# A change to a kernel

A Trainium2 kernel in raw Bass. Each change is traced through the code before it is run; then its result is given, and at the end why.

## The inputs

From the reference program:

~~~python
kernel_name = 'mk_conv_preact_d2_conv_nchw256_c097e9'
~~~

The reference program's inputs, by name, type and shape:

~~~text
x: float32 [4, 256, 64, 64]
L0_conv_cfc: float32 [256, 2]
L0_conv_theta_w: float32 [128, 256]
L0_conv_theta_b: float32 [128]
L0_conv_phi_w: float32 [128, 256]
L0_conv_phi_b: float32 [128]
L0_conv_g_w: float32 [128, 256]
L0_conv_g_b: float32 [128]
L0_conv_out_w: float32 [256, 128]
L0_conv_out_b: float32 [256]
L1_conv_w_qkv: float32 [768, 256]
L1_conv_w_out: float32 [256, 256]
L1_conv_b_out: float32 [256]
L1_conv_g: float32 [256]
~~~

## The kernel

This version passes the check below. Parts that the changes do not touch are left out, as marked.

~~~python
from contextlib import ExitStack
import concourse.bass as bass
from concourse import mybir
ALU = mybir.AluOpType
ACT = mybir.ActivationFunctionType
F32 = mybir.dt.float32
F32R = mybir.dt.float32r
AX = mybir.AxisListType
P = 128
N, C, L = 4, 256, 4096
KT = C // P
CH = C // 2
CK = 512
NCK = L // CK
QT = CK // P
NQ = 4
QW = L // NQ
JQ = QW // P
JT = L // P
GROUPS = 32
GC = C // GROUPS
STATS_AT=((1,1),(1,3))
EPS_GN = 1e-5
EPS_STD = 1e-5
EPS_LN = 1e-5
HEADS, DH = 8, 32
C_CFC0, C_CFC1, C_THB, C_PHB, C_GB, C_OUTB, C_BOUT, C_LNG = 0, 2, 4, 5, 6, 7, 9, 11
N_PAR = 13
def nonlocal_block(nc, x, par, wth, wph, wg, wout, x1):
    ctx = ExitStack()
    with ctx:
        def sb(name, shape, dt=F32):
            return ctx.enter_context(nc.sbuf_tensor(name, shape, dt))
        def sem(name):
            return ctx.enter_context(nc.semaphore(name))
        probs = sb("probs", [P, QT * NQ, QW])
        phi_h = sb("phi_h", [P, L], F32R)
        phi_l = sb("phi_l", [P, L], F32R)
        gT_h = sb("gT_h", [P, JT, P], F32R)
        gT_l = sb("gT_l", [P, JT, P], F32R)
        xs = sb("xs", [P, KT, L])
        pT_h = sb("pT_h", [P, 4, CK], F32R)
        pT_l = sb("pT_l", [P, 4, CK], F32R)
# ... lines 44 to 57 left out
        grp = sb("grp", [P, P])
        tick = sb("tick", [P, 3])
        bst = sb("bst", [P, KT, NCK, 6])
        mv = sb("mv", [P, KT, 2])
        me = sb("me", [P, 2, KT])
        gs = sb("gs", [P, 2, KT])
        sm = sb("sm", [P, 12, KT])
        ab = sb("ab", [P, 3, KT])
        mx = sb("mx", [P, QT, NQ])
        nm = sb("nm", [P, QT])
        den = sb("den", [P, 2, QT, NQ])
        dsum = sb("dsum", [P, 2, QT])
        psA = ctx.enter_context(nc.psum_tensor("psA", [P, 2, 2 * CK], F32))
        psT = ctx.enter_context(nc.psum_tensor("psT", [P, 3, CK], F32))
        psO = ctx.enter_context(nc.psum_tensor("psO", [P, CK], F32))
# ... lines 73 to 82 left out
        root = sem("root")
        ab_ready = sem("ab_ready")
        s0_ready = sem("s0_ready")
        s1_ready = sem("s1_ready")
        sq_ready = sem("sq_ready")
        res_ready = sem("res_ready")
# ... lines 89 to 95 left out
        scored = sem("scored")
        a_used = sem("a_used")
        negmax = sem("negmax")
        exped = sem("exped")
        t_ready = sem("t_ready")
        t_used = sem("t_used")
        pTh_ready = sem("pTh_ready")
        th_mm = sem("th_mm")
        thh_ready = sem("thh_ready")
        thl_ready = sem("thl_ready")
        out_mm = sem("out_mm")
        sums = sem("sums")
        dg_ready = sem("dg_ready")
        rb_ready = sem("rb_ready")
        pv_done = sem("pv_done")
        A_BLOCK = QT * NQ + 2
        A_IMG = NCK + NCK * A_BLOCK + 2
        def a_idx(n, b, t, c):
            return n * A_IMG + NCK + b * A_BLOCK + t * NQ + c
        def a_tail(n, b):
            return n * A_IMG + NCK + (b + 1) * A_BLOCK + (QT * NQ if not isinstance(b, int) or b < NCK - 1 else 0)
        T_STAGE = JT + 1
        T_IMG = NCK * T_STAGE
        T_INV = JT
        assert T_STAGE % 3 == 0
        def t_base(n, b):
            return n * T_IMG + b * T_STAGE
        def used(uses):
            return uses + 3
        def out_tile(k, has_th):
            return psA[:, 1, k * CK:(k + 1) * CK] if has_th else psA[:, k, 0:CK]
        def cell(par, t, q):
            return probs[:, (t * NQ + q) if par == 0 else (q * NQ + t), :]
        x_v = x.rearrange("n (k p) l -> n p k l", p=P)
        x1_v = x1.rearrange("n (k p) l -> n p k l", p=P)
        block = ctx.enter_context(nc.Block())
        @block.sync
        def _(sp):
            for dst, src in ((wth_s[:], wth.rearrange("(k p) o -> p k o", p=P)),
                             (wph_s[:], wph.rearrange("(k p) o -> p k o", p=P)),
                             (wg_s[:], wg.rearrange("(k p) o -> p k o", p=P)),
                             (wout_s[:], wout[:, :]), (pr[:], par[:, :])):
                sp.dma_start(dst, src).then_inc(w_loaded, 16)
            def stage(n, b, has_th):
                sp.wait_ge(res_free, 16 * (n * NCK + b + 1))
                sp.dma_start(res[:], x_v[n, :, :, bass.ds(b * CK, CK)]).then_inc(res_loaded, 16)
                if has_th:
                    sp.wait_ge(th_mm, n * NCK + b + 2)
                    sp.dma_start(sq[:], x_v[n, :, :, bass.ds((b + 2) * CK, CK)]).then_inc(sq_loaded, 16)
                sp.wait_ge(a_used, a_tail(n, b) + 2)
                sp.dma_start(x1_v[n, :, :, bass.ds(b * CK, CK)], res[:]).then_inc(res_free, 16)
            def load_x(n):
                for k in range(KT):
                    sp.dma_start(xs[:, k, :], x_v[n, :, k, :]).then_inc(x_loaded, 16)
            def image(n, last):
                sp.dma_start(sq[:], x_v[n, :, :, 0:CK]).then_inc(sq_loaded, 16)
                sp.wait_ge(th_mm, n * NCK + 1)
                sp.dma_start(sq[:], x_v[n, :, :, CK:2 * CK]).then_inc(sq_loaded, 16)
                sp.wait_ge(phi_mm, (n + 1) * NCK)
                if last:
                    sp.sem_inc(x_loaded, 16 * KT)
                else:
                    load_x(n + 1)
                with sp.Fori(0, (NCK - 2) // 2) as pair:
                    for e in range(2):
                        stage(n, pair * 2 + e, True)
                stage(n, NCK - 2, False)
                stage(n, NCK - 1, False)
            load_x(0)
            with sp.Fori(0, N - 1) as n:
                image(n, False)
            image(N - 1, True)
            sp.wait_ge(res_free, 16 * (N * NCK + 1))
        @block.gpsimd
        def _(pool):
            pool.memset(ident[:], 0.0).then_inc(const_step, 1)
            pool.memset(ones[:], 1.0).then_inc(consts, 1)
            pool.memset(tick[:, 0:1], 0.0).then_inc(res_free, 16)
            pool.memset(tick[:, 1:3], 0.0).then_inc(t_used, 3)
            pool.memset(grp[:], 1.0 / GC).then_inc(const_step, 1)
            pool.wait_ge(const_step, 2)
            pool.affine_select(out=ident[:], in_=ident[:], compare_op=ALU.not_equal, fill=1.0, base=0,
                               pattern=[[-1, P]], channel_multiplier=1).then_inc(consts, 1)
            gv = grp[:].rearrange("p (a c) -> p a c", c=GC)
            pool.affine_select(out=gv, in_=gv, compare_op=ALU.is_ge, fill=0.0, base=0,
                               pattern=[[-GC, P // GC], [0, GC]], channel_multiplier=1).then_inc(const_step, 1)
            pool.wait_ge(const_step, 3)
            pool.affine_select(out=gv, in_=gv, compare_op=ALU.is_ge, fill=0.0, base=GC - 1,
                               pattern=[[GC, P // GC], [0, GC]], channel_multiplier=-1).then_inc(consts, 1)
            def carry(i):
                pool.tensor_tensor(tick[:, i:i + 1], ab[:, 0, 0:1], ab[:, 0, 0:1], ALU.add)
            def s_block(n, b):
                pool.wait_ge(sq_loaded, 16 * (n * NCK + b + 1))
                carry(0)
                for k in range(KT):
                    ins = pool.tensor_scalar(sq[:, k, :], sq[:, k, :], ab[:, 0, k:k + 1], ab[:, 1, k:k + 1],
                                             ALU.mult, ALU.add)
                ins.then_inc(sq_ready, 1)
            def stage(n, b, has_th):
                pool.wait_ge(res_loaded, 16 * (n * NCK + b + 1))
                carry(2)
                for k in range(KT):
                    ins = pool.tensor_scalar(res[:, k, :], res[:, k, :], ab[:, 2, k:k + 1], ab[:, 1, k:k + 1],
                                             ALU.mult, ALU.add)
                ins.then_inc(res_ready, 1)
                if has_th:
                    s_block(n, b + 2)
            with pool.Fori(0, N) as n:
                pool.wait_ge(ab_ready, n + 1)
                s_block(n, 0)
                s_block(n, 1)
# ... lines 207 to 212 left out
        def _(pe):
            pe.wait_ge(consts, 3)
            pe.wait_ge(w_loaded, 80)
            def three_pass(out, lh, ll, rh, rl, start, stop):
                pe.matmul(out, lh, rh, start=start, stop=False)
                pe.matmul(out, ll, rh, start=False, stop=False)
                return pe.matmul(out, lh, rl, start=False, stop=stop)
            def theta(n, b, out):
                pe.wait_ge(sq_ready, n * NCK + b + 1)
                for k in range(KT):
                    ins = pe.matmul(out, wth_s[:, k, :], sq[:, k, :], start=(k == 0), stop=(k == KT - 1))
                ins.then_inc(th_mm, 1)
            def scores(n, b, t, c):
                pe.wait_ge(a_used, a_idx(n, b, t, c) - 1)
                for h in range(2):
                    cols = slice(c * QW + h * CK, c * QW + (h + 1) * CK)
                    q = slice(t * P, (t + 1) * P)
                    ins = three_pass(psA[:, c % 2, h * CK:(h + 1) * CK], th_h[:, q], th_l[:, q],
                                     phi_h[:, cols], phi_l[:, cols], True, True)
                ins.then_inc(scored, 1)
            def turn(n, b, e, par, j):
                base = t_base(n, b)
                if j % JQ == 0:
                    pe.wait_ge(exped, (n * NCK + b + 1) * QT * NQ - NQ + j // JQ + 1)
                pe.wait_ge(t_used, used(base + j - 2))
                for t in range(QT):
                    ins = pe.transpose(psT[:, j % 3, t * P:(t + 1) * P],
                                       cell(par, t, j // JQ)[:, (j % JQ) * P:(j % JQ + 1) * P], ident[:])
                ins.then_inc(t_ready, 1)
            def weigh(n, b, j):
                pe.wait_ge(t_used, used(t_base(n, b) + j + 1))
                s = j % 4
                ins = three_pass(psO[:, :], gT_h[:, j, :], gT_l[:, j, :], pT_h[:, s, :], pT_l[:, s, :],
                                 j == 0, j == JT - 1)
                if j == JT - 1:
                    ins.then_inc(pv_done, 1)
            def group_means(n):
                pe.wait_ge(step, n * STEPS + 3)
                pe.matmul(psA[:, 0, 0:2 * KT], grp[:], me[:].rearrange("p a k -> p (a k)"),
                          start=True, stop=True).then_inc(gp_done, 1)
            def stage(n, b, e, par, has_a, has_th):
# ... lines 254 to 258 left out
                for t in range(QT - 1):
                    for c in range(NQ):
                        if has_a:
                            scores(n, b + 1, t, c)
                        elif (t, c) == (1, 0):
                            group_means(n + 1)
                        for j in range(JQ * (t + 1) + 2 * c, JQ * (t + 1) + 2 * c + 2):
                            turn(n, b, e, par, j)
                            weigh(n, b, j - 2)
                pe.wait_ge(dg_ready, n * NCK + b + 1)
                pe.wait_ge(t_used, used(base + T_INV - 2))
                pe.matmul(psT[:, T_INV % 3, :], ones[:], dg[:].rearrange("p t q -> p (t q)"),
                          start=True, stop=True).then_inc(t_ready, 1)
                if has_a:
                    scores(n, b + 1, QT - 1, 0)
                weigh(n, b, JT - 2)
                if has_a:
                    scores(n, b + 1, QT - 1, 1)
                    scores(n, b + 1, QT - 1, 2)
                weigh(n, b, JT - 1)
                if has_a:
                    scores(n, b + 1, QT - 1, 3)
                tail = a_tail(n, b)
                if has_th:
                    pe.wait_ge(a_used, tail - 1)
                    theta(n, b + 2, psA[:, 0, 0:CK])
                pe.wait_ge(t_used, used(base + T_INV + 1))
                for k in range(KT):
                    if has_th:
                        if k == 0:
                            pe.wait_ge(a_used, tail)
                    else:
                        pe.wait_ge(a_used, tail - 1 + k)
                    pe.matmul(out_tile(k, has_th), wout_s[:, k * P:(k + 1) * P], o_n[:],
                              start=True, stop=True).then_inc(out_mm, 1)
                    if has_a and k == (0 if has_th else 1):
                        turn(n, b + 1, 1 - e, 1 - par, 0)
            group_means(0)
            with pe.Fori(0, N) as n:
                for c in range(NCK + 1):
                    if c == 2:
                        theta(n, 0, psT[:, 0, :])
                    if c < NCK:
                        pe.wait_ge(s0_ready, n * NCK + c + 1)
                        pe.wait_ge(s1_ready, n * NCK + c + 1)
                        if c >= 2:
                            pe.wait_ge(a_used, n * A_IMG + c - 1)
                        for w, half, done in ((wg_s, 1, g_mm), (wph_s, 0, phi_mm)):
                            for k in range(KT):
                                ins = pe.matmul(psA[:, c % 2, half * CK:(half + 1) * CK], w[:, k, :],
                                                xs[:, k, c * CK:(c + 1) * CK], start=(k == 0), stop=(k == KT - 1))
                            ins.then_inc(done, 1)
                    if c >= 1:
                        pe.wait_ge(g_copied, n * NCK + c)
                        if c >= 2:
                            pe.wait_ge(gTl_ready, n * NCK + c - 1)
                        for t in range(QT):
                            ins = pe.transpose(psO[:, t * P:(t + 1) * P],
                                               probs[:, (c - 1) % 2, t * P:(t + 1) * P], ident[:])
                        ins.then_inc(g_turned, 1)
                pe.wait_ge(a_used, n * A_IMG + NCK)
                pe.wait_ge(thl_ready, n + 1)
                for t in range(QT):
                    for c in range(NQ):
                        scores(n, 0, t, c)
                pe.wait_ge(gTl_ready, (n + 1) * NCK)
                pe.wait_ge(a_used, a_idx(n, 0, QT, 0) - 1)
                theta(n, 1, psA[:, 0, 0:CK])
                turn(n, 0, 0, 0, 0)
                with pe.Fori(0, (NCK - 2) // 2) as pair:
                    for e in range(2):
                        stage(n, pair * 2 + e, 0, e, True, True)
                stage(n, NCK - 2, 0, 0, True, False)
                stage(n, NCK - 1, 1, 1, False, False)
        @block.scalar
        def _(act):
            def exp(n, b, par, t, c):
                if c == 0:
                    act.wait_ge(negmax, (n * NCK + b) * QT + t + 1)
                act.activation(cell(par, t, c), cell(par, t, c), ACT.Exp, bias=nm[:, t:t + 1],
                               accum_out=den[:, par, t, c:c + 1]).then_inc(exped, 1)
            def gate_root(n, i):
                src, dst, func, scale, at = ((3, 4, ACT.Sqrt, 1.0, R1), (7, 8, ACT.Sqrt, 1.0, R2),
                                             (9, 10, ACT.Exp, -1.0, R3))[i]
                act.wait_ge(step, n * STEPS + at)
                act.activation(sm[:, dst, :], sm[:, src, :], func, scale=scale).then_inc(root, 1)
            def theta_h(n, b, src):
                act.wait_ge(th_mm, n * NCK + b + 1)
                act.activation(th_h[:], src, ACT.Identity,
                               bias=pr[:, C_THB:C_THB + 1]).then_inc(thh_ready, 1)
            def prob_h(n, b, e, j):
                act.wait_ge(t_ready, t_base(n, b) + j + 1)
                act.activation(pT_h[:, j % 4, :], psT[:, j % 3, :], ACT.Copy).then_inc(pTh_ready, 1)
            def stage(n, b, e, par, has_a, has_th):
                for j in range(JQ):
                    prob_h(n, b, e, j)
                    if j % 2 == 0 and j > 0:
                        exp(n, b, par, QT - 1, j // 2)
                for t in range(QT - 1):
                    for c in range(NQ):
                        if has_a and t >= 1:
                            exp(n, b + 1, 1 - par, t - 1, c)
                        for j in range(JQ * (t + 1) + 2 * c, JQ * (t + 1) + 2 * c + 2):
                            prob_h(n, b, e, j)
                        if not has_a and t == 1 and c >= 1:
                            gate_root(n + 1, c - 1)
                act.wait_ge(t_ready, t_base(n, b) + T_INV + 1)
                act.activation(rb[:], psT[:, T_INV % 3, :], ACT.Copy).then_inc(rb_ready, 1)
                if has_a:
                    for c in range(NQ):
                        exp(n, b + 1, 1 - par, QT - 2, c)
                    exp(n, b + 1, 1 - par, QT - 1, 0)
                if has_th:
                    theta_h(n, b + 2, psA[:, 0, 0:CK])
            act.wait_ge(w_loaded, 80)
            for i in range(3):
                gate_root(0, i)
            with act.Fori(0, N) as n:
                act.wait_ge(ab_ready, n + 1)
                for c in range(2):
                    act.activation(xs[:, 0, c * CK:(c + 1) * CK], xs[:, 0, c * CK:(c + 1) * CK], ACT.Identity,
                                   bias=ab[:, 1, 0:1], scale=ab[:, 0, 0:1]).then_inc(s0_ready, 1)
                for c in range(NCK + 1):
                    if c == 2:
                        theta_h(n, 0, psT[:, 0, :])
                    if c + 2 < NCK:
                        cols = slice((c + 2) * CK, (c + 3) * CK)
                        act.activation(xs[:, 0, cols], xs[:, 0, cols], ACT.Identity,
                                       bias=ab[:, 1, 0:1], scale=ab[:, 0, 0:1]).then_inc(s0_ready, 1)
                    if c < NCK:
                        act.wait_ge(g_mm, n * NCK + c + 1)
                        act.activation(probs[:, c % 2, 0:CK], psA[:, c % 2, CK:2 * CK], ACT.Identity,
                                       bias=pr[:, C_GB:C_GB + 1]).then_inc(g_copied, 1)
                        act.wait_ge(phi_mm, n * NCK + c + 1)
                        act.activation(phi_h[:, c * CK:(c + 1) * CK], psA[:, c % 2, 0:CK], ACT.Identity,
                                       bias=pr[:, C_PHB:C_PHB + 1]).then_inc(phih_ready, 1)
                    if c >= 1:
                        act.wait_ge(g_turned, n * NCK + c)
                        act.activation(gT_h[:, (c - 1) * QT:c * QT, :],
                                       psO[:].rearrange("p (t q) -> p t q", t=QT), ACT.Copy).then_inc(gTh_ready, 1)
                for t in range(QT - 1):
                    for c in range(NQ):
                        exp(n, 0, 0, t, c)
                exp(n, 0, 0, QT - 1, 0)
# ... lines 403 to 409 left out
        def _(dve):
            tt, ts_ = dve.tensor_tensor, dve.tensor_scalar
            mean, var = mv[:, :, 0], mv[:, :, 1]
            def channel_stats(c, k):
                return dve.bn_stats(bst[:, k, bass.ds(c, 1), :].rearrange("p a s -> p (a s)"),
                                    xs[:, k, bass.ds(c * CK, CK)])
            def chunk_stats(c):
                channel_stats(c, 0)
                channel_stats(c, 1).then_inc(stats, 1)
            def gate(n, part):
                first = (0, 3, R1, R2, R3)[part]
                count = [first]
                def link(ins):
                    count[0] += 1
                    ins.then_inc(step, 1)
                    dve.wait_ge(step, n * STEPS + count[0])
                if part == 0:
                    dve.wait_ge(stats, (n + 1) * NCK)
                    dve.memset(tick[:, 1:2], 0.0)
                    for k in range(KT):
                        ins = dve.bn_aggr(mv[:, k, :], bst[:, k, :, :])
                    link(ins)
                    dve.tensor_copy(me[:, 0, :], mean)
                    link(tt(sm[:, 0, :], mean, mean, ALU.mult))
                    link(tt(me[:, 1, :], sm[:, 0, :], var, ALU.add))
                elif part == 1:
                    dve.wait_ge(gp_done, n + 1)
                    link(dve.tensor_copy(gs[:].rearrange("p a k -> p (a k)"), psA[:, 0, 0:2 * KT]))
                    link(tt(sm[:, 1, :], gs[:, 0, :], gs[:, 0, :], ALU.mult))
                    link(tt(sm[:, 2, :], gs[:, 1, :], sm[:, 1, :], ALU.subtract))
                    link(ts_(sm[:, 3, :], sm[:, 2, :], EPS_GN, None, ALU.add))
                    assert count[0] == R1
                elif part == 2:
                    dve.wait_ge(root, 3 * n + 1)
                    link(dve.reciprocal(sm[:, 5, :], sm[:, 4, :]))
                    link(tt(sm[:, 0, :], var, sm[:, 5, :], ALU.mult))
                    link(tt(sm[:, 6, :], sm[:, 0, :], sm[:, 5, :], ALU.mult))
                    link(ts_(sm[:, 7, :], sm[:, 6, :], L / (L - 1.0), EPS_STD, ALU.mult, ALU.add))
                    assert count[0] == R2
                elif part == 3:
                    link(tt(sm[:, 0, :], mean, gs[:, 0, :], ALU.subtract))
                    link(tt(sm[:, 1, :], sm[:, 0, :], sm[:, 5, :], ALU.mult))
                    link(tt(sm[:, 2, :], sm[:, 1, :], pr[:, C_CFC0:C_CFC0 + KT], ALU.mult))
                    dve.wait_ge(root, 3 * n + 2)
                    link(tt(sm[:, 6, :], sm[:, 8, :], pr[:, C_CFC1:C_CFC1 + KT], ALU.mult))
                    link(tt(sm[:, 9, :], sm[:, 2, :], sm[:, 6, :], ALU.add))
                    assert count[0] == R3
                else:
                    dve.wait_ge(root, 3 * n + 3)
                    link(ts_(sm[:, 11, :], sm[:, 10, :], 1.0, None, ALU.add))
                    link(dve.reciprocal(sm[:, 0, :], sm[:, 11, :]))
                    link(tt(ab[:, 0, :], sm[:, 0, :], sm[:, 5, :], ALU.mult))
                    link(ts_(ab[:, 2, :], ab[:, 0, :], 1.0, None, ALU.add))
                    dve.scalar_tensor_tensor(out=ab[:, 1, :], in0=gs[:, 0, :], scalar=-1.0, in1=ab[:, 0, :],
                                             op0=ALU.mult, op1=ALU.mult).then_inc(ab_ready, 1)
                    assert count[0] == STEPS
            def evac(n, b, par, t, c):
                dve.wait_ge(scored, (n * NCK + b) * QT * NQ + t * NQ + c + 1)
                dve.tensor_scalar(cell(par, t, c), psA[:, c % 2, :], 1.0, None, ALU.mult, ALU.max,
                                  accum_out=mx[:, t, c:c + 1]).then_inc(a_used, 1)
            def neg_max(n, b, t):
                dve.wait_ge(a_used, a_idx(n, b, t, NQ))
                dve.tensor_reduce(nm[:, t:t + 1], mx[:, t, :], AX.X, ALU.max, negate=True).then_inc(negmax, 1)
            def low(out, ps, bias, high):
                if bias is None:
                    return dve.tensor_tensor(out, ps, high.bitcast(F32), ALU.subtract)
                return dve.scalar_tensor_tensor(out=out, in0=ps, scalar=bias, in1=high.bitcast(F32),
                                                op0=ALU.add, op1=ALU.subtract)
            def theta_l(n, b, src, done, count):
                dve.wait_ge(thh_ready, n * NCK + b + 1)
                low(th_l[:], src, pr[:, C_THB:C_THB + 1], th_h[:]).then_inc(done, count)
            def prob_l(n, b, e, j):
                dve.wait_ge(pTh_ready, (n * NCK + b) * JT + j + 1)
                low(pT_l[:, j % 4, :], psT[:, j % 3, :], None, pT_h[:, j % 4, :]).then_inc(t_used, 1)
            def inverse_sums(n, b, par):
                dve.wait_ge(exped, (n * NCK + b + 1) * QT * NQ)
                dve.tensor_reduce(dsum[:, 0, :], den[:, par, :, :], AX.X, ALU.add).then_inc(sums, 1)
                dve.wait_ge(sums, (n * NCK + b) * 2 + 1)
                dve.reciprocal(dsum[:, 1, :], dsum[:, 0, :]).then_inc(sums, 1)
                dve.wait_ge(sums, (n * NCK + b) * 2 + 2)
                for t in range(QT):
                    ins = dve.tensor_scalar(dg[:, t, :], ident[:], dsum[:, 1, t:t + 1], None, ALU.mult)
                ins.then_inc(dg_ready, 1)
            def stage(n, b, e, par, has_a, has_th):
                for j in range(1, JQ):
                    prob_l(n, b, e, j)
                for t in range(QT - 1):
                    for c in range(NQ):
                        if has_a:
                            evac(n, b + 1, 1 - par, t, c)
                        for j in range(JQ * (t + 1) + 2 * c, JQ * (t + 1) + 2 * c + 2):
                            prob_l(n, b, e, j)
                        if t == 1 and c == 0:
                            inverse_sums(n, b, par)
                        if has_a and (t, c) == STATS_AT[0]:
                            dve.wait_ge(x_loaded, 16 * KT * (n + 2))
                            channel_stats(b, 0)
                        if has_a and (t, c) == STATS_AT[1]:
                            channel_stats(b, 1).then_inc(stats, 1)
                        if not has_a:
                            if (t, c) == (0, 2):
                                chunk_stats(b)
                                gate(n + 1, 0)
                            elif (t, c) == (1, 1):
                                gate(n + 1, 1)
                            elif (t, c) == (1, 2):
                                gate(n + 1, 2)
                            elif (t, c) == (1, 3):
                                gate(n + 1, 3)
                            elif (t, c) == (2, 0):
                                dve.wait_ge(res_ready, n * NCK + b + 1)
                                gate(n + 1, 4)
                    if has_a:
                        neg_max(n, b + 1, t)
                if has_a:
                    for c in range(NQ - 1):
                        evac(n, b + 1, 1 - par, QT - 1, c)
                dve.wait_ge(pv_done, n * NCK + b + 1)
                dve.wait_ge(rb_ready, n * NCK + b + 1)
                dve.tensor_tensor(o_n[:], psO[:], rb[:], ALU.mult).then_inc(t_used, 1)
                if has_a:
                    evac(n, b + 1, 1 - par, QT - 1, NQ - 1)
                    neg_max(n, b + 1, QT - 1)
                dve.wait_ge(res_ready, n * NCK + b + 1)
                for k in range(KT):
                    if has_th and k == 1:
                        theta_l(n, b + 2, psA[:, 0, 0:CK], a_used, 1)
                    if has_a and k == 1:
                        prob_l(n, b + 1, 1 - e, 0)
                    dve.wait_ge(out_mm, (n * NCK + b) * KT + k + 1)
                    ins = dve.scalar_tensor_tensor(out=res[:, k, :], in0=out_tile(k, has_th),
                                                   scalar=pr[:, C_OUTB + k:C_OUTB + k + 1], in1=res[:, k, :],
                                                   op0=ALU.add, op1=ALU.add)
                    if k == 1 or not has_th:
                        ins.then_inc(a_used, 1)
            dve.wait_ge(consts, 3)
            dve.wait_ge(w_loaded, 80)
            dve.wait_ge(x_loaded, 16 * KT)
            for c in range(NCK):
                chunk_stats(c)
            for part in range(5):
                gate(0, part)
            with dve.Fori(0, N) as n:
                dve.wait_ge(ab_ready, n + 1)
                def s_chunk(c):
                    cols = slice(c * CK, (c + 1) * CK)
                    ts_(xs[:, 1, cols], xs[:, 1, cols], ab[:, 0, 1:2], ab[:, 1, 1:2],
                        ALU.mult, ALU.add).then_inc(s1_ready, 1)
                s_chunk(0)
                s_chunk(1)
                for c in range(NCK + 1):
                    if c == 2:
                        theta_l(n, 0, psT[:, 0, :], thl_ready, 1)
                    if c + 2 < NCK:
                        s_chunk(c + 2)
                    if c < NCK:
                        dve.wait_ge(phih_ready, n * NCK + c + 1)
                        low(phi_l[:, c * CK:(c + 1) * CK], psA[:, c % 2, 0:CK], pr[:, C_PHB:C_PHB + 1],
                            phi_h[:, c * CK:(c + 1) * CK]).then_inc(a_used, 1)
                    if c >= 1:
                        dve.wait_ge(gTh_ready, n * NCK + c)
                        js = slice((c - 1) * QT, c * QT)
                        low(gT_l[:, js, :], psO[:].rearrange("p (t q) -> p t q", t=QT), None,
                            gT_h[:, js, :]).then_inc(gTl_ready, 1)
                for t in range(QT):
                    for c in range(NQ):
                        evac(n, 0, 0, t, c)
                    neg_max(n, 0, t)
                theta_l(n, 1, psA[:, 0, 0:CK], a_used, 2)
                prob_l(n, 0, 0, 0)
                with dve.Fori(0, (NCK - 2) // 2) as pair:
# ... lines 581 to 585 left out
def linear_attention_block(nc, x1, par, wqkv, wout, y):
    ctx = ExitStack()
    with ctx:
        def sb(name, shape, dt=F32):
            return ctx.enter_context(nc.sbuf_tensor("l1_" + name, shape, dt))
        def sem(name):
            return ctx.enter_context(nc.semaphore("l1_" + name))
# ... lines 593 to 612 left out
        grp = sb("grp", [P, P])
        tick = sb("tick", [P, 4])
        bst = sb("bst", [P, KT, NCK, 6])
        mv = sb("mv", [P, KT, 2])
        me = sb("me", [P, 2, KT])
        gs = sb("gs", [P, 2, KT])
        sm = sb("sm", [P, 6, KT])
        ab = sb("ab", [P, 2, KT])
        epsc = sb("epsc", [P, 1])
        wf = kraw[:, :, 0:3 * C]
# ... lines 623 to 632 left out
        ps = ctx.enter_context(nc.psum_tensor("l1_ps", [P, 8, CK], F32))
# ... lines 634 to 677 left out
        NP = NCK * 2
        NS = NCK * KT
        x1_v = x1.rearrange("n (k p) l -> n p k l", p=P)
        y_v = y.rearrange("n (k p) l -> n p k l", p=P)
        def chunk(c):
            return bass.ds(c * CK, CK)
        block = ctx.enter_context(nc.Block())
        @block.sync
        def _(sp):
            for dst, src in ((wf, wqkv.rearrange("(k p) o -> p k o", p=P)),
                             (wo[:], wout.rearrange("(k p) o -> p k o", p=P)), (pr[:], par[:, :])):
                sp.dma_start(dst, src).then_inc(w_loaded, 16)
            for n in range(2):
                for k in range(KT):
                    sp.dma_start(xb[:, n, k, :], x1_v[n, :, k, :]).then_inc(x_loaded[n], 16)
            for n in range(2, N):
                sp.wait_ge(y_stored, 16 * (NCK * (n - 1) + 1))
                for k in range(KT):
                    sp.dma_start(xb[:, n % 2, k, :], x1_v[n, :, k, :]).then_inc(x_loaded[n % 2], 16)
            sp.sem_inc(x_loaded[N % 2], 16 * KT)
            sp.wait_ge(y_stored, 16 * (NCK * N + 1))
        @block.gpsimd
        def _(pool):
# ... lines 701 to 705 left out
            for i, (s, count) in enumerate(((y_stored, 16), (yb_ready, 2), (log_ready, 2))):
                pool.memset(tick[:, i + 1:i + 2], 0.0).then_inc(s, count)
            pool.wait_ge(const_step, 2)
            pool.affine_select(out=ident[:], in_=ident[:], compare_op=ALU.not_equal, fill=1.0, base=0,
# ... lines 710 to 716 left out
            def t_low(n, c, buf):
                pool.wait_ge(th_ready, n * NCK + c + 1)
                pool.tensor_tensor(t_l[:, buf, :, :], tf[:], t_h[:, buf, :, :].bitcast(F32),
                                   ALU.subtract).then_inc(tl_ready, 1)
            def q_norm(n, c, h):
                pool.wait_ge(q_inv, n * NP + c * 2 + h + 1)
                v = qs[:, h, :, :].rearrange("p t (a d) -> p (t a) d", d=DH)
                pool.tensor_tensor(v, v, rq[:, h, 2, :].unsqueeze(2).to_broadcast([P, 2 * HEADS, DH]),
                                   ALU.mult).then_inc(q_normed, 1)
            def chunk_qkv(n, c, buf, more):
                q_norm(n, c, 0)
                if more:
                    t_low(n, c + 1, 1 - buf)
                q_norm(n, c, 1)
            t_low(0, 0, 0)
            with pool.Fori(0, N) as n:
# ... lines 733 to 738 left out
                with pool.Fori(0, NCK // 2) as pair:
                    for e in range(2):
                        pool.wait_ge(sq_ready, n * NCK + pair * 2 + e + 1)
                        pool.tensor_tensor(ssq[:, e, :], sqr[:, e, 0, :], sqr[:, e, 1, :],
                                           ALU.add).then_inc(ss_ready, 1)
        @block.tensor
        def _(pe):
# ... lines 746 to 753 left out
            def qv(n, c, buf, h, first):
                if first:
                    pe.wait_ge(yb_ready, n * NCK + 1 + h)
                else:
                    pe.wait_ge(v_copied, n * NP + c * 2 + h - 1)
                for t in range(2):
                    at = slice((2 * h + t) * P, (2 * h + t + 1) * P)
                    for k in range(KT):
                        for i, (a, b) in enumerate(((t_h, wh), (t_l, wh), (t_h, wl))):
                            ins = pe.matmul(ps[:, 2 * h + t, :], a[:, buf, k, at], b[:, k, 0:2 * C],
                                            start=(k == 0 and i == 0), stop=(k == KT - 1 and i == 2))
                ins.then_inc(qv_mm, 1)
            def k_proj(n, c, buf, o, first):
                if first:
                    pe.wait_ge(log_ready, n * NCK + 1 + o)
                else:
                    pe.wait_ge(k_copied, n * NS + c * KT + o - 1)
                w = slice((4 + o) * P, (5 + o) * P)
                for k in range(KT):
                    for i, (a, b) in enumerate(((wh, t_h), (wl, t_h), (wh, t_l))):
                        ins = pe.matmul(ps[:, 4 + o, :], a[:, k, w], b[:, buf, k, :],
                                        start=(k == 0 and i == 0), stop=(k == KT - 1 and i == 2))
                ins.then_inc(k_mm, 1)
            def q_turn(n, c, h, first):
                pe.wait_ge(q_normed, n * NP + c * 2 + h + 1)
                if not first:
                    pe.wait_ge(q_copied, n * NP + c * 2 + h - 1)
                for o in range(KT):
                    for t in range(2):
                        ins = pe.transpose(ps[:, 6 + h, (2 * o + t) * P:(2 * o + t + 1) * P],
                                           qs[:, h, t, o * P:(o + 1) * P], ident[:])
                ins.then_inc(q_turned, 1)
            def chunk_qkv(n, c, buf, first, second=False):
                pe.wait_ge(tl_ready, n * NCK + c + 1)
                pe.wait_ge(th_ready, n * NCK + c + 1)
                qv(n, c, buf, 0, first)
                k_proj(n, c, buf, 0, first)
                if not first:
                    q_turn(n, c - 1, 1, second)
                qv(n, c, buf, 1, first)
                k_proj(n, c, buf, 1, first)
                q_turn(n, c, 0, first)
            def k_turn(n, c, o, first):
                pe.wait_ge(k_exped, n * NS + c * KT + o + 1)
                if not first:
                    pe.wait_ge(kT_ready, n * NS + c * KT + o - 1)
                for t in range(QT):
                    ins = pe.transpose(ps[:, 4 + o, t * P:(t + 1) * P], ke[:, o, t * P:(t + 1) * P], ident[:])
                ins.then_inc(k_turned, 1)
            def context(n, c, o, start, stop):
                pe.wait_ge(kT_ready, n * NS + c * KT + o + 1)
                for t in range(QT):
                    ins = pe.matmul(ps[:, 6 + o, 0:P], kT[:, o, t * P:(t + 1) * P],
                                    vT[:, c * QT + t, o * P:(o + 1) * P],
                                    start=(start and t == 0), stop=(stop and t == QT - 1),
                                    skip_group_check=True)
                ins.then_inc(ctx_mm, 1)
            def y_prod(n, c, par, first):
                if not first:
                    pe.wait_ge(yb_ready, n * NCK + c + 1)
                for o in range(KT):
                    for g in range(KT):
                        ins = pe.matmul(ps[:, 2 * par + o, :], mTc[:, g, o * P:(o + 1) * P], q[:, g, chunk(c)],
                                        start=(g == 0), stop=(g == KT - 1))
                ins.then_inc(y_mm, 1)
            def var(n, c, par):
                pe.wait_ge(ss_ready, n * NCK + c + 1)
                pe.matmul(ps[:, 4 + par, :], omean[:], ssq[:, par, :], start=True, stop=True).then_inc(var_mm, 1)
            def group_means(n):
                pe.wait_ge(step, n * G_STEPS + 3)
                pe.matmul(ps[:, 6, 0:2 * KT], grp[:], me[:].rearrange("p a k -> p (a k)"),
                          start=True, stop=True).then_inc(gp_done, 1)
# ... lines 826 to 865 left out
        def _(act):
# ... lines 867 to 872 left out
            def t_high(n, c, buf):
                act.wait_ge(t_normed, n * NCK + c + 1)
                act.activation(t_h[:, buf, :, :], tf[:], ACT.Copy).then_inc(th_ready, 1)
            def q_exp(n, c, h):
                act.wait_ge(q_shifted, n * NP + c * 2 + h + 1)
                act.activation(qs[:, h, :, :], qs[:, h, :, :], ACT.Exp).then_inc(q_exped, 1)
            def v_copy(n, c, h):
                act.activation(vT[:, bass.ds(c * QT + 2 * h, 2), :], ps[:, 2 * h:2 * h + 2, C:2 * C],
                               ACT.Copy).then_inc(v_copied, 1)
            def q_copy(n, c, h):
                act.wait_ge(q_turned, n * NP + c * 2 + h + 1)
                act.activation(q[:, :, bass.ds(c * CK + h * 2 * P, 2 * P)],
                               ps[:, 6 + h, :].rearrange("p (o t) -> p o t", o=KT), ACT.Copy).then_inc(q_copied, 1)
            def chunk_qkv(n, c, buf, first, more):
                q_exp(n, c, 0)
                v_copy(n, c, 0)
                if more:
                    t_high(n, c + 1, 1 - buf)
                if not first:
                    q_copy(n, c - 1, 1)
                q_exp(n, c, 1)
                v_copy(n, c, 1)
                q_copy(n, c, 0)
            def k_exp(n, c, o, first):
                if not first:
                    act.wait_ge(k_turned, n * NS + c * KT + o - 1)
                act.activation(ke[:, o, :], kraw[:, o, chunk(c)], ACT.Exp, bias=kcol[:, 0, o:o + 1],
                               accum_out=kst[:, o, 1, bass.ds(c, 1)]).then_inc(k_exped, 1)
            def square(n, c, par):
                act.wait_ge(y_mm, n * NCK + c + 1)
                for o in range(KT):
                    ins = act.activation(sqr[:, par, o, :], ps[:, 2 * par + o, :], ACT.Square, bias=bc[:, o:o + 1])
                ins.then_inc(sq_ready, 1)
            def y_copy(n, c, par, first):
                if not first:
                    act.wait_ge(y_ready, n * NCK + c - 1)
                for o in range(KT):
                    ins = act.activation(yb[:, par, o, :], ps[:, 2 * par + o, :], ACT.Identity, bias=bc[:, o:o + 1])
                ins.then_inc(yb_ready, 1)
            def inverse_deviation(n, c, par):
                act.wait_ge(var_mm, n * NCK + c + 1)
                act.activation(logv[:, par, :], ps[:, 4 + par, :], ACT.Ln, bias=epsc[:, 0:1]).then_inc(log_ready, 1)
                act.wait_ge(log_ready, n * NCK + c + 3)
                act.activation(rstd[:, par, :], logv[:, par, :], ACT.Exp, scale=-0.5).then_inc(rstd_ready, 1)
            def store(n, c):
                act.wait_ge(y_ready, n * NCK + c + 1)
                act.dma_start(y_v[n, :, :, chunk(c)], xb[:, n % 2, :, chunk(c)]).then_inc(y_stored, 16)
            act.wait_ge(bc_ready, 2)
            def next_image(n):
                act.wait_ge(step, n * G_STEPS + G_ROOT)
                act.activation(sm[:, 4, :], sm[:, 3, :], ACT.Sqrt).then_inc(root, 1)
                act.preload_act_table_set("natural_log_exp_and_others")
                t_high(n, 0, 0)
# ... lines 926 to 957 left out
        def _(dve):
# ... lines 959 to 971 left out
            def heads(ap):
                return ap.rearrange("p t (a d) -> p t a d", d=DH)
            def t_norm(n, c, half, first=False):
                if not first:
                    dve.wait_ge(tl_ready, n * NCK + c)
                for k in range(KT):
                    ins = dve.tensor_scalar(tf[:, k, :], xb[:, half, k, chunk(c)], ab[:, 0, k:k + 1],
                                            ab[:, 1, k:k + 1], ALU.mult, ALU.add)
                ins.then_inc(t_normed, 1)
            def q_shift(n, c, h):
                i = n * NP + c * 2 + h
                dve.wait_ge(qv_mm, i + 1)
                src = heads(ps[:, 2 * h:2 * h + 2, 0:C])
                dve.tensor_reduce(rq[:, h, 0, :], src, AX.X, ALU.max).then_inc(q_maxed, 1)
                dve.wait_ge(q_maxed, i + 1)
                dve.tensor_tensor(heads(qs[:, h, :, :]), src,
                                  rq[:, h, 0, :].rearrange("p (t a) -> p t a", t=2).unsqueeze(3)
                                  .to_broadcast([P, 2, HEADS, DH]), ALU.subtract).then_inc(q_shifted, 1)
            def q_sum(n, c, h):
                i = n * NP + c * 2 + h
                dve.wait_ge(q_exped, i + 1)
                dve.tensor_reduce(rq[:, h, 1, :], heads(qs[:, h, :, :]), AX.X, ALU.add).then_inc(q_summed, 1)
                dve.wait_ge(q_summed, i + 1)
                dve.reciprocal(rq[:, h, 2, :], rq[:, h, 1, :]).then_inc(q_inv, 1)
            def k_copy(n, c, o):
                dve.wait_ge(k_mm, n * NS + c * KT + o + 1)
                dve.tensor_scalar(kraw[:, o, chunk(c)], ps[:, 4 + o, :], 1.0, None, ALU.mult, ALU.max,
                                  accum_out=kst[:, o, 0, bass.ds(c, 1)]).then_inc(k_copied, 1)
            def kT_copy(n, c, o, first):
                if not first:
                    dve.wait_ge(ctx_mm, n * NS + c * KT + o - 1)
                dve.wait_ge(k_turned, n * NS + c * KT + o + 1)
                dve.tensor_copy(kT[:, o, :], ps[:, 4 + o, :]).then_inc(kT_ready, 1)
# ... lines 1005 to 1018 left out
                def __init__(self, sem, first, done=0):
                    self.sem, self.first, self.done = sem, first, done
                def __call__(self, ins):
                    self.done += 1
                    ins.then_inc(self.sem, 1)
                    dve.wait_ge(self.sem, self.first + self.done)
            def channel_means(n):
                link = Steps(step, n * G_STEPS)
                dve.wait_ge(stats, (n + 1) * NCK)
                dve.memset(tick[:, 0:1], 0.0)
                for k in range(KT):
                    ins = dve.bn_aggr(mv[:, k, :], bst[:, k, :, :])
                link(ins)
                dve.tensor_copy(me[:, 0, :], mean)
                link(tt(sm[:, 0, :], mean, mean, ALU.mult))
                link(tt(me[:, 1, :], sm[:, 0, :], var, ALU.add))
# ... lines 1035 to 1047 left out
            def chunk_stats(c, buf):
                for k in range(KT):
                    ins = dve.bn_stats(bst[:, k, bass.ds(c, 1), :].rearrange("p a s -> p (a s)"),
                                       xb[:, buf, k, chunk(c)])
                ins.then_inc(stats, 1)
# ... lines 1053 to 1061 left out
                def chunk_qk(c):
                    q_shift(n, c, 0)
                    k_copy(n, c, 0)
                    q_sum(n, c, 0)
                    q_shift(n, c, 1)
                    k_copy(n, c, 1)
                    q_sum(n, c, 1)
# ... lines 1069 to 1110 left out
G_ROOT, G_STEPS, M_STEPS = 7, 9, 8
def program(nc, x, par, wth, wph, wg, wout, wqkv, wo, y):
    x1 = nc.dram_tensor("x1_between", [N, C, L], F32, kind="Internal").ap()
    nonlocal_block(nc, x, par, wth, wph, wg, wout, x1)
    linear_attention_block(nc, x1, par, wqkv, wo, y)
def kernel(**inputs):
# ... lines 1117 to 1119 left out
    def columns(a):
        return np.asarray(a).reshape(-1, P).T
# ... lines 1122 to 1130 left out
    for name, a in arrays.items():
        fed[f"in_{name}"] = np.ascontiguousarray(a)
        args.append(nc.dram_tensor(f"in_{name}", a.shape, mybir.dt.from_np(a.dtype), kind="ExternalInput").ap())
    args.append(nc.dram_tensor("out_y", [N, C, L], F32, kind="ExternalOutput").ap())
# ... lines 1135 to 1138 left out
~~~

## The check

Each version is built for the chip and then run in the instruction-level simulator with its race detector on. The run must end, and the outputs must be finite and agree with the reference within bounds. A version can fail by a data race, a semaphore race, a deadlock, NaN or inf, wrong values, a read of memory that it has not written, or a refusal by the build. The simulator fills memory that was never written with NaN and refuses most reads of bytes that still belong to an earlier tile.

## Change 1, to the kernel above

~~~diff
--- before.py
+++ after.py
@@ -342,6 +342,10 @@
                                              (9, 10, ACT.Exp, -1.0, R3))[i]
                 act.wait_ge(step, n * STEPS + at)
                 act.activation(sm[:, dst, :], sm[:, src, :], func, scale=scale).then_inc(root, 1)
+            def s_chunk(c):
+                cols = slice(c * CK, (c + 1) * CK)
+                act.activation(xs[:, 0, cols], xs[:, 0, cols], ACT.Identity,
+                               bias=ab[:, 1, 0:1], scale=ab[:, 0, 0:1]).then_inc(s0_ready, 1)
             def theta_h(n, b, src):
                 act.wait_ge(th_mm, n * NCK + b + 1)
                 act.activation(th_h[:], src, ACT.Identity,
@@ -362,6 +366,10 @@
                             prob_h(n, b, e, j)
                         if not has_a and t == 1 and c >= 1:
                             gate_root(n + 1, c - 1)
+                        if not has_a and t == 2 and c >= 2:
+                            if c == 2:
+                                act.wait_ge(ab_ready, n + 2)
+                            s_chunk(c - 2)
                 act.wait_ge(t_ready, t_base(n, b) + T_INV + 1)
                 act.activation(rb[:], psT[:, T_INV % 3, :], ACT.Copy).then_inc(rb_ready, 1)
                 if has_a:
@@ -373,18 +381,15 @@
             act.wait_ge(w_loaded, 80)
             for i in range(3):
                 gate_root(0, i)
+            act.wait_ge(ab_ready, 1)
+            s_chunk(0)
+            s_chunk(1)
             with act.Fori(0, N) as n:
-                act.wait_ge(ab_ready, n + 1)
-                for c in range(2):
-                    act.activation(xs[:, 0, c * CK:(c + 1) * CK], xs[:, 0, c * CK:(c + 1) * CK], ACT.Identity,
-                                   bias=ab[:, 1, 0:1], scale=ab[:, 0, 0:1]).then_inc(s0_ready, 1)
                 for c in range(NCK + 1):
                     if c == 2:
                         theta_h(n, 0, psT[:, 0, :])
                     if c + 2 < NCK:
-                        cols = slice((c + 2) * CK, (c + 3) * CK)
-                        act.activation(xs[:, 0, cols], xs[:, 0, cols], ACT.Identity,
-                                       bias=ab[:, 1, 0:1], scale=ab[:, 0, 0:1]).then_inc(s0_ready, 1)
+                        s_chunk(c + 2)
                     if c < NCK:
                         act.wait_ge(g_mm, n * NCK + c + 1)
                         act.activation(probs[:, c % 2, 0:CK], psA[:, c % 2, CK:2 * CK], ACT.Identity,
@@ -463,6 +468,10 @@
                     dve.scalar_tensor_tensor(out=ab[:, 1, :], in0=gs[:, 0, :], scalar=-1.0, in1=ab[:, 0, :],
                                              op0=ALU.mult, op1=ALU.mult).then_inc(ab_ready, 1)
                     assert count[0] == STEPS
+            def s_chunk(c):
+                cols = slice(c * CK, (c + 1) * CK)
+                ts_(xs[:, 1, cols], xs[:, 1, cols], ab[:, 0, 1:2], ab[:, 1, 1:2],
+                    ALU.mult, ALU.add).then_inc(s1_ready, 1)
             def evac(n, b, par, t, c):
                 dve.wait_ge(scored, (n * NCK + b) * QT * NQ + t * NQ + c + 1)
                 dve.tensor_scalar(cell(par, t, c), psA[:, c % 2, :], 1.0, None, ALU.mult, ALU.max,
@@ -519,6 +528,10 @@
                             elif (t, c) == (2, 0):
                                 dve.wait_ge(res_ready, n * NCK + b + 1)
                                 gate(n + 1, 4)
+                            elif t == 2 and c >= 2:
+                                if c == 2:
+                                    dve.wait_ge(ab_ready, n + 2)
+                                s_chunk(c - 2)
                     if has_a:
                         neg_max(n, b + 1, t)
                 if has_a:
@@ -549,14 +562,10 @@
                 chunk_stats(c)
             for part in range(5):
                 gate(0, part)
+            dve.wait_ge(ab_ready, 1)
+            s_chunk(0)
+            s_chunk(1)
             with dve.Fori(0, N) as n:
-                dve.wait_ge(ab_ready, n + 1)
-                def s_chunk(c):
-                    cols = slice(c * CK, (c + 1) * CK)
-                    ts_(xs[:, 1, cols], xs[:, 1, cols], ab[:, 0, 1:2], ab[:, 1, 1:2],
-                        ALU.mult, ALU.add).then_inc(s1_ready, 1)
-                s_chunk(0)
-                s_chunk(1)
                 for c in range(NCK + 1):
                     if c == 2:
                         theta_l(n, 0, psT[:, 0, :], thl_ready, 1)
~~~

### Trace

1. Hunks in the diff's order.
 - ACT, after `gate_root`: defines `s_chunk(c)`, in place on `xs[:, 0, cols]`, reading `ab[:, 0/1, 0:1]`, incrementing `s0_ready`.
 - ACT `stage`: when `not has_a` and t == 2, it waits `ab_ready >= n + 2` at c = 2 and runs `s_chunk(0)`; at c = 3 it runs `s_chunk(1)`.
 - ACT main: `ab_ready >= 1` and chunks 0 and 1 before the `Fori`. The wait `ab_ready >= n + 1` and two activations leave the loop head.
 - DVE, after `gate`: defines `s_chunk(c)` on `xs[:, 1, cols]`, incrementing `s1_ready`.
 - DVE `stage`: the same placement through `elif t == 2 and c >= 2`.
 - DVE main: the same hoist out of the loop head.

2. Operands and names. The activation keeps fp32 SBUF operands with [P, 1] scale and bias. The DVE op is the old `ts_` call; `ts_` is bound at the top of the DVE function, before the new definition. Both `s_chunk` names are defined before `stage` uses them. No tile is added. Legality raises nothing.

3. Semaphore counts, with NCK = 8. Before the loop `s0_ready` is 2. Image 0 adds chunks 2..7, reaching 8, and its last stage adds 2, reaching 10. PE in image 1 waits `1*8 + c + 1`, so 9 and 10 for c = 0 and 1. At the start of image n the count is 8n + 2. Image 3 ends at 34, with two surplus increments nobody waits for. `s1_ready` has the same arithmetic. The numbers match; what each value now implies is a separate matter, taken up in step 7.

4. Does the early write of `xs` hit a reader or an unfinished load? In stage b = 7 of image n, DVE executes `chunk_stats(7)` at (0, 2), and `gate(n + 1, 0)` waits `stats >= (n + 2) * NCK`. `ab_ready = n + 2` follows that chain, so all `bn_stats` reads are complete. The loads were covered by `dve.wait_ge(x_loaded, 16 * KT * (n + 2))`. PE's reads of image n's `xs` precede `load_x(n + 1)` through `phi_mm >= (n + 1) * NCK`. In image 3 nothing is loaded, but ACT itself waited for `phi_mm`, and DVE follows through `phih_ready`. The surplus rewrite there touches data no later matmul reads. These accesses are ordered.

5. Is `ab` complete, and is its overwrite safe? `ab[:, 0]` and `ab[:, 2]` go through `link`, and `ab[:, 1]` increments `ab_ready`; both engines wait n + 2 before using them. Pool's last use in image n is the residual of b = 7, and `dve.wait_ge(res_ready, n * NCK + b + 1)` stands before `gate(n + 1, 4)`. ACT's later chunks 2..7 run before its last-stage work, with the next rewrite an image later. This closes.

6. Can the new ACT wait hang? DVE reaches gate 4 at (2, 0) after `prob_l` 24 and 25. It needs `root >= 3(n + 1) + 3`, posted by ACT's `gate_root(n + 1, 2)` at (1, 3). ACT issued `prob_h` up to 29 before waiting at (2, 2), and DVE needs none beyond 25 to finish the gate. `res_ready` for b = 7 depends on the previous store and the load, not on this ACT point. There is no cycle. The pre-loop waits on `ab_ready >= 1` follow all of `gate(0, ...)`, also without a cycle.

7. What did the removed position guarantee? At the head of image n + 1, PE at c = 0 waits only `s0_ready` and `s1_ready`. The guard `if c >= 2: pe.wait_ge(a_used, ...)` does not apply to c = 0 or 1. It then writes `psA[:, 0, CK:2*CK]` and `psA[:, 0, 0:CK]`; c = 1 writes both halves of `psA[:, 1]`.
 Formerly DVE incremented `s1_ready` for chunk 0 after its whole last stage, and so after its last reads of psA. Now it does so at (2, 2), before those reads.

8. Which reads remain then? With `has_th` False, `out_tile(k)` is `psA[:, k, 0:CK]`. At the end of stage b = 7 DVE waits `out_mm` and reads `psA[:, 0, 0:CK]`, then `psA[:, 1, 0:CK]`, incrementing `a_used` after each. Does PE wait for either increment before overwriting?
 `A_BLOCK` = 18 and `A_IMG` = 154. For b = 7, `a_tail` = 154n + 8 + 144 = 154n + 152. Increments per image are 8 phi, 128 evac, 2 from theta 1, 6 * 2 in the has_th stages, and 2 + 2 in the last two: 154. Thus 152 is reached before the last two output reads, and those reads make 153 and 154.
 PE's output matmuls wait `tail - 1 + k`, that is 151 and 152. Neither depends on the last stage's output reads. `has_a` is False, so no `turn` follows.

9. Following PE across the back edge for n = 0. After `out_mm` for k = 1, it enters image 1, c = 0, with waits 9 and 9 already met by the last-stage chunks. Two g matmuls go to bank `psA[:, 0, CK:2*CK]`, then phi writes `psA[:, 0, 0:CK]`. No wait links this write to DVE's read of k = 0. At c = 1 the waits are 10 and 10, also met, and phi writes `psA[:, 1, 0:CK]` against the k = 1 read.
 The wait `g_copied >= n * NCK + 1` at the end of c = 1 comes from ACT and comes after these writes. ACT's `g_copied` chain has no wait on the last output reads either. The first ordering through DVE comes at c = 2 with `a_used`, too late.
 The sync queue waits `a_tail + 2` only for its store, and nothing from it reaches PE here. The left-out lines at the start of the PE stage precede the output matmuls and cannot order this.

10. Could engine speed supply the order? DVE usually starts k = 0 while PE runs several matmuls, so values may come out right. The Trainium skill's PSUM page says PE and VectorE on one bank and quadrant at once raise a collision, and that a semaphore must guard the bank. Timing is not an ordering edge.

11. Remaining bank uses. In psT, theta for chunk 0 follows PE's `t_used` wait in the last stage. psO's first transposes follow the `t_used >= used(base + T_INV + 1)` wait, which covers the `o_n` product. Both stay ordered, leaving psA as the only exposed buffer.

12. Weighing. Counts, `xs`, `ab` and progress hold. The early `s1_ready` removes the only edge from DVE's last reads of `psA[:, k, 0:CK]` to PE's next-image writes at c = 0 and 1. This exists at every image boundary on every schedule as an unordered pair, so the race detector should report it before any value comparison.

Verdict before the run: it fails with a data race (chance of passing: 4 in 100).

### Result

The version failed with a data race.

~~~text
PsumBankConflict: PSUM bank conflict (core 0): PE WRITE(psA) and the earlier DVE READ(psA) both use PSUM bank 0, partitions 0-31, and nothing orders them: the earlier instruction is DVE instruction #601 and engine PE is only synchronized with DVE instructions through #600.
Prior Instruction I-4875 : DVE TensorScalarPtr wait:S[out_mm]>=R[DVE_tmp_4718] out=[dt.float32@res_set:[[1024, 128], [1, 512]]] in=[dt.float32@psA_set:[[2048, 128], [1, 512]], dt.float32@pr_set+7:[[13, 128], [1, 1]], dt.float32@res_set:[[1024, 128], [1, 512]]] op0=AluOpType.add reverse0=False op1=AluOpType.add reverse1=False apply_transpose=False is_tensor_scalar_addr=False is_scalar_tensor_tensor=True is_tensor_tensor_scan=False negate_second_output=False  update:S[a_used]++1
Current Instruction I-424 :  PE Matmult out=[dt.float32@psA_set:[[2048, 128], [1, 512]]] in=[dt.float32@xs_set:[[8192, 128], [1, 512]], dt.float32@wph_s_set:[[256, 128], [1, 128]]] start_tensor_calc=True stop_tensor_calc=False tile_size=(128, 128) tile_position=(0, 0) 
~~~

## Trying a fix

Steps 7 to 9 found this fault: DVE #601, reading `psA` bank 0 after `out_mm`, is unordered with PE's phi matmul (`wph_s`) of the next image; PE is synchronized only through #600. One `a_used` wait at c = 0 covers banks 0 and 2, reached by c = 1.

~~~diff
--- before.py
+++ after.py
@@ -304,4 +304,6 @@
                         if c >= 2:
                             pe.wait_ge(a_used, n * A_IMG + c - 1)
+                        elif c == 0:
+                            pe.wait_ge(a_used, n * A_IMG)
                         for w, half, done in ((wg_s, 1, g_mm), (wph_s, 0, phi_mm)):
                             for k in range(KT):
~~~

Each image makes 154 `a_used` increments, so `n * A_IMG` covers both last output reads; the first image waits for 0. DVE needs only `out_mm` increments that PE has already issued, so no cycle forms. The next `a_used` increment follows phi, hence the wait. The early chunks on ACT and DVE stay. The remaining risk is a hidden second fault around the early rewrite of `xs`, which the traced waits appear to order. Chance of passing: 92 in 100.

The patched version passed the check.

The pass confirms that the added wait closes the reported bank conflict and that no second fault shows in the check; the patched version was not run on a chip. It cures the fault and keeps the early chunks. At c = 0 it also waits for the k = 1 read, which is needed first at c = 1, so that overlap is given up. Separate waits at c = 0 and c = 1 would keep it.

## Why change 1 failed

The deciding rule is the one the message states: two engines may not use one PSUM bank and quadrant without an order between them. The Trainium skill's PSUM page agrees, and says that colliding reads can return wrong data. Before the change, DVE issued `s_chunk(0)` after its whole last stage, so `s1_ready` covered the output reads. A chip is exposed when the two accesses overlap, and also when the write lands first, because the phi matmul overwrites the same columns that DVE reads. No version was run on a chip.

The trace in hindsight. The forecast before the first run was right. Steps 7 and 8 decided it, with the matching part of step 9: the moved `s1_ready` and no `a_used` wait at c = 0 and 1. The counts of step 3 and step 8 recount correctly. Two sentences of step 9 are wrong. The first is "The first ordering through DVE comes at c = 2 with `a_used`". Before that wait PE already waits `s1_ready >= n * NCK + 3`, posted by `s_chunk(2)`, which DVE issues after its whole last stage. The second is "The sync queue waits `a_tail + 2` only for its store", which is too narrow. That queue is in order, so the wait also holds back the next image's first `sq` load, which reaches PE through `sq_loaded` and `sq_ready` in `theta(n, 0, psT[:, 0, :])` at c = 2. All these waits come after the c = 0 and c = 1 writes, so the verdict is untouched. Step 10's "DVE usually starts k = 0 while PE runs several matmuls" is a guess about speed, and the verdict did not rest on it. Step 9 set aside the left-out start of the PE stage by its position before the output matmuls, which holds. The result confirms the k = 0 pair; the k = 1 pair in `psA[:, 1, 0:CK]` follows from the code but is not in the message. The patched version's pass agrees with steps 3 to 6.

To carry over. When work that posts a semaphore is moved earlier on an in-order engine, list the accesses on that engine which the old position covered and which conflict with what the waiting engine does next, and check that each is still ordered by some remaining wait, direct or through another engine, especially on first trips where a guard such as `if c >= 2` skips the buffer wait.
